# A change to a kernel

A Trainium2 kernel in raw Bass. Each change is traced through the code before it is run; then its result is given, and at the end why.

## The inputs

The reference program's inputs, by name, type and shape:

~~~text
x: float32 [4, 1024, 256]
ctx_1024: float32 [4, 154, 256]
g_xattn: float32 [1]
g_ffn: float32 [1]
L0_xattn_w_sim: float32 [768]
L0_xattn_b_sim: float32 [1]
L0_xattn_W_qv: float32 [1024, 256]
L0_xattn_b_qv: float32 [256]
L0_ffn_w_gate: float32 [768, 256]
L0_ffn_w_up: float32 [768, 256]
L0_ffn_w_down: float32 [256, 768]
~~~

## The kernel

This version passes the check below. Parts that the changes do not touch are left out, as marked.

~~~python
from contextlib import ExitStack
import concourse.bass as bass
from concourse import mybir
from concourse.alu_op_type import AluOpType as ALU
F32 = mybir.dt.float32
F32R = mybir.dt.float32r
F16 = mybir.dt.float16
BF16 = mybir.dt.bfloat16
I16 = mybir.dt.int16
U16 = mybir.dt.uint16
I32 = mybir.dt.int32
ACT = mybir.ActivationFunctionType
AX = mybir.AxisListType
RMAX = bass.bass_isa.ReduceOp.max
ds = bass.ds
P = 128
B, S, D = 4, 1024, 256
J = 154
JP = J // 2
FF = 768
KD = D // P
KF = FF // P
TOK = B * S
TB = S // P
NP = TB // 2
PT = 2 * P
HALF = TOK // 2
NU = 2 * KF
CH = 512
NC = TOK // CH
CD = 256
ND = TOK // CD
SLOTS = 4
QB = 32
NB = FF * D // P // QB
WE = FF * D // P
QMAX = 32767.0
EPS = 1e-12
LN_EPS = 1e-5
COLS = 320
W_SCALE = 2.0 ** 11
def build(nc, x, ctx, g_xattn, g_ffn, w_sim, b_sim, w_qv, b_qv, w_gate, w_up, w_down, out):
# ... lines 43 to 50 left out
    def place(where, name, shape, dt, size_of={F32: 4, F32R: 4, I32: 4, F16: 2, BF16: 2, I16: 2, U16: 2}):
        n = size_of[dt]
        for k in shape[1:]:
            n *= k
        at = where[0]
        where[0] += -(-n // 32) * 32
        assert where[0] <= where[1], (name, where)
        return nc.alloc_sbuf_tensor_at(name, shape, dt, offset=at)
# ... lines 59 to 75 left out
    hid = place(copy_of(r_hid), "hid", [P, KF, TOK], F32)
# ... lines 77 to 84 left out
    wuh = place(a, "wuh", [P, KD, FF], F16)
    wul = place(a, "wul", [P, KD, FF], F16)
# ... lines 87 to 93 left out
    au = place(a, "au", [P, 2, HALF], I16)
    pq = [place(a, "pq0", [P, HALF], I16), place(copy_of(r_wg), "pq1", [P, HALF], I16)]
    oq = place(copy_of(r_tmp), "oq", [P, 2, KF, CD], I16)
    a = copy_of(r_x)
    oh = place(a, "oh", [P, 2, KF, CD], F16)
    ol = place(a, "ol", [P, 2, KF, CD], F16)
    xo = place([r_wg[0], r_wu[1]], "xo", [P, SLOTS, CD // P, D], F32)
# ... lines 101 to 106 left out
    xa = place(a, "xa", [P, B * TB, D], F32)
    hT = place(a, "hT", [P, 2, KD, S], F32)
    hqT = place(a, "hqT", [P, 2, KD, S], F32)
    prT = place(a, "prT", [P, 2, KD, S], F32)
    h = place(a, "h", [P, 2, TB, D], F32)
# ... lines 112 to 119 stand in the diff
    aT = place(a, "aT", [JP, 3, 2, PT], F32)
    a = copy_of(r_wd)
    cbi = place(a, "cbi", [P, 2, J], F32)
# ... lines 123 to 150 left out
    c_sm, c_sa, c_pw, c_wt, c_dn = col(), col(), col(), col(), col(3)
# ... lines 152 to 154 left out
    c_su, c_ru, c_cu, c_sp, c_rp, c_cp = (col() for _ in range(6))
    c_ko, c_koq, c_so, c_ro, c_co, c_ft, c_fin = (col() for _ in range(7))
    ps = [nc.alloc_psum_tensor(f"ps{i}", [P, 4, 512], F32) for i in range(2)]
# ... lines 158 to 166 left out
    with ExitStack() as stack:
        def sem(name):
            return stack.enter_context(nc.semaphore(name))
        x0_in = [sem(f"x0_in{i}") for i in range(NP)]
        xr_in = [sem(f"xr_in{i}") for i in range(1, B)]
        cx_in = [sem(f"cx_in{i}") for i in range(B)]
        small_in, wsim_in, wqv_in = sem("small_in"), sem("wsim_in"), sem("wqv_in")
        wffn_in = [sem(f"wffn_in{i}") for i in range(3)]
        x1_out = sem("x1_out")
        xo_in = [sem(f"xo_in{i}") for i in range(SLOTS)]
        out_out = [sem(f"out_out{i}") for i in range(SLOTS)]
        iota_rdy, pid_ps, pid_rdy, ident_rdy, mhalf_rdy, ones_rdy, rows_ps, tanh_rdy, bs_rdy, w2b_rdy = map(
            sem, ("iota_rdy", "pid_ps", "pid_rdy", "ident_rdy", "mhalf_rdy", "ones_rdy", "rows_ps", "tanh_rdy", "bs_rdy", "w2b_rdy"))
        wcol_ps, wcol_rdy, txb_rdy = map(sem, ("wcol_ps", "wcol_rdy", "txb_rdy"))
        bn_done, mv_done, vp_done, rstd_rdy, nmr_rdy, hv_rdy, ha_norm_rdy, xb_rdy = map(
            sem, ("bn_done", "mv_done", "vp_done", "rstd_rdy", "nmr_rdy", "hv_rdy", "ha_norm_rdy", "xb_rdy"))
        cxT_ps, cxT_rdy, cbi_ps, cbi_rdy, cp_rdy = map(
            sem, ("cxT_ps", "cxT_rdy", "cbi_ps", "cbi_rdy", "cp_rdy"))
        hT_ps, hT_rdy, sc_ps, nm_rdy, exp_rdy, ri_rdy, a_rdy = map(
            sem, ("hT_ps", "hT_rdy", "sc_ps", "nm_rdy", "exp_rdy", "ri_rdy", "a_rdy"))
        at_ps, aT_rdy, hq_ps, hqT_rdy, pr_rdy = map(sem, ("at_ps", "aT_rdy", "hq_ps", "hqT_rdy", "pr_rdy"))
        m1_rdy, diag_rdy, m_ps, ngm_rdy, eb_rdy, ha_rdy, hp_rdy, hsum_rdy, hs_rdy, hc_ps, crs_rdy, hc_rdy, we_rdy = map(
            sem, ("m1_rdy", "diag_rdy", "m_ps", "ngm_rdy", "eb_rdy", "ha_rdy", "hp_rdy", "hsum_rdy", "hs_rdy", "hc_ps", "crs_rdy",
# ... lines 190 to 195 stand in the diff
        l_f_ps, l_x1_rdy, l_bn_done, l_mv_done, l_vp_done, l_rstd_rdy, l_y_rdy, l_yT_ps = map(
            sem, ("l_f_ps", "l_x1_rdy", "l_bn_done", "l_mv_done", "l_vp_done", "l_rstd_rdy", "l_y_rdy", "l_yT_ps"))
        loc_rdy, all_rdy, chain, scales = map(sem, ("loc_rdy", "all_rdy", "chain", "scales"))
# ... lines 199 to 205 stand in the diff
        oq0_rdy, oqs0_rdy, oh0_rdy, dnl_ps, finl_rdy, outl_out = map(
            sem, ("oq0_rdy", "oqs0_rdy", "oh0_rdy", "dnl_ps", "finl_rdy", "outl_out"))
        oqa_rdy, sgn_rdy, oqs_rdy, oh_rdy, os_rdy, dn_ps, fin_rdy = map(
            sem, ("oqa_rdy", "sgn_rdy", "oqs_rdy", "oh_rdy", "os_rdy", "dn_ps", "fin_rdy"))
        passed = sem("passed")
# ... lines 211 to 215 left out
        def bank_of(q):
            return slice(q * CH, (q + 1) * CH)
        def ps_half(hf):
            return ps[hf][:].rearrange("p a n -> p (a n)")
# ... lines 220 to 230 stand in the diff
            if m == 2:
                return (wdh, wdl)[low][:, 2 * q:2 * q + 2, :].rearrange("p k n -> p (k n)")
            return ((wgh, wgl), (wuh, wul))[m][low][:, :, q * D:(q + 1) * D]
# ... lines 234 to 239 left out
        def down_ps(par):
            return ps[0][:, par * (CD // P):(par + 1) * (CD // P), 0:D]
        def ge(eng, s, n):
            if not isinstance(n, int) or n > 0:
                eng.wait_ge(s, n)
# ... lines 245 to 252 left out
        def _(sp):
# ... lines 254 to 271 left out
            sp.wait_ge(x1_out, 16 * B)
            sp.wait_ge(unit_ps, 3 * NU)
            sp.wait_ge(o_rdy, NU + 1)
# ... lines 275 to 295 left out
        def _(pool):
            pool.memset(mhalf, -0.5).then_inc(mhalf_rdy, 1)
            def row_std(n):
                pool.wait_ge(vp_done, n + 1)
                q = slice((2 * n) % (2 * TB), (2 * n) % (2 * TB) + 2)
# ... lines 301 to 307 left out
                    pool.tensor_tensor(rstd2[:, t:t + 1], vp2[:, t:t + 1], mhalf[:, 0:1], ALU.pow).then_inc(l_rstd_rdy, 1)
            def weight_q(m, i):
                if i == 0:
# ... lines 311 to 321 stand in the diff
                for t in range(TB // 2, TB):
                    i_ = pool.tensor_scalar(h[:, par, t, :], h[:, par, t, :], eb[:, t:t + 1], 1.0, ALU.mult, ALU.mult)
                i_.then_inc(hp_rdy, 1)
            def row_pair(b):
                par = b % 2
                pool.wait_ge(hp_rdy, b + 1)
                pool.tensor_tensor(h[:, par, 4:6, :], h[:, par, 4:6, :], h[:, par, 6:8, :], ALU.add).then_inc(hsum_rdy, 1)
            def row_add(b):
                par = b % 2
                pool.wait_ge(ha_rdy, b + 1)
                pool.tensor_tensor(h[:, par, 0:2, :], h[:, par, 0:2, :], h[:, par, 2:4, :], ALU.add).then_inc(hsum_rdy, 1)
                pool.wait_ge(hsum_rdy, 3 * b + 2)
                pool.tensor_tensor(h[:, par, 0:2, :], h[:, par, 0:2, :], h[:, par, 4:6, :], ALU.add).then_inc(hsum_rdy, 1)
                pool.wait_ge(hsum_rdy, 3 * b + 3)
                pool.tensor_tensor(h[:, par, 0, :], h[:, par, 0, :], h[:, par, 1, :], ALU.add).then_inc(hs_rdy, 1)
            def bias_x(n):
                wait_h(pool, n)
                if n == 0:
                    pool.wait_ge(txb_rdy, 1)
                x_ = xa[:, 2 * n:2 * n + 2, :]
                pool.tensor_tensor(x_, x_, txb[:].unsqueeze(1).broadcast_to([P, 2, D]), ALU.add).then_inc(xb_rdy, 1)
# ... lines 343 to 345 left out
            for m in range(N + LAG):
                b, s = m // NP, m % NP
                if s == 3 and 4 <= m < N + 4:
                    for n in range(2):
# ... lines 350 to 370 stand in the diff
                pool.wait_ge(loc_rdy, n)
                pool.partition_all_reduce(c_all[:, n:n + 1], c_loc[:, n:n + 1], P, RMAX).then_inc(all_rdy, 1)
            def gate_int(u):
                pool.tensor_scalar(half_of(gq, u), half_of(hid, u), c_cg, 1.0, ALU.mult, ALU.mult).then_inc(gqp_rdy, 1)
            def sigmoid_int(u):
                pool.wait_ge(sig_rdy, u + 1)
                pool.wait_ge(p_rdy, u)
                pool.tensor_scalar(sq[0][:], half_of(hid, u), 65536.0, 1.0, ALU.mult, ALU.mult).then_inc(sqp_rdy, 1)
# ... lines 379 to 381 left out
            for u in range(2, NU, 2):
                sigmoid_int(u)
                if u + 3 < NU:
# ... lines 385 to 389 left out
        def _(pe):
# ... lines 391 to 415 left out
            def score(n):
                b, s, par = place_of(n)
                pe.wait_ge(hT_rdy, n + 1)
                pe.wait_ge(cp_rdy, b + 1)
                ge(pe, nm_rdy, n)
                if n in W_AT:
                    pe.wait_ge(wall_rdy, W_AT.index(n) + 1)
                for t in range(2):
                    q = slice(s * PT + t * P, s * PT + (t + 1) * P)
                    for d in range(KD):
                        mm = pe.matmul(s_bank[:, t * J:(t + 1) * J], hT[:, par, d, q], cp[:, par, d, :],
                                       start=d == 0, stop=d == KD - 1)
                mm.then_inc(sc_ps, 1)
# ... lines 429 to 436 left out
            def attend(n):
                b, s, par = place_of(n)
                pe.wait_ge(aT_rdy, n + 1)
                ge(pe, hqT_rdy, n)
# ... lines 441 to 444 left out
                mm.then_inc(hq_ps, 1)
            def project(n, largest_of=None):
                b, s, par = place_of(n)
                pe.wait_ge(pr_rdy, n + 1)
                ge(pe, x1_rdy, n - 1)
                for t in range(2):
                    q = slice(s * PT + t * P, s * PT + (t + 1) * P)
                    o_ = last_f(t) if n == L else f_bank[n % 2][:, t * D:(t + 1) * D]
                    for d in range(KD):
                        pe.matmul(o_, hqT[:, par, d, q], wv[:, KD + d, :], start=d == 0, stop=False)
                    for d in range(KD):
                        pe.matmul(o_, prT[:, par, d, q], wv[:, 2 * KD + d, :], start=False, stop=False)
                    for d in range(KD):
                        mm = pe.matmul(o_, hT[:, par, d, q], we[:, par, d, :], start=False, stop=d == KD - 1)
                    if t == 0 and largest_of is not None:
                        batch_max(largest_of)
                    if n == L:
                        mm.then_inc(l_f_ps, 1)
                if n < L:
                    mm.then_inc(f_ps, 1)
            def project_first(b):
# ... lines 466 to 469 left out
                ge(pe, x1_rdy, n - 1)
                for t in range(2):
                    q = slice(t * P, (t + 1) * P)
# ... lines 473 to 477 left out
            def project_rest(b):
                n, par = b * NP, b % 2
                pe.wait_ge(we_rdy, b + 1)
# ... lines 481 to 504 left out
            def batch_max(b):
                pe.wait_ge(diag_rdy, b + 1)
                pe.wait_ge(cbi_rdy, min(b + 2, B))
                pe.matmul(m_bank[:, 0:P], ones[:], diag[:], start=True, stop=True).then_inc(m_ps, 1)
            def batch_cols(b):
                pe.wait_ge(hs_rdy, b + 1)
                pe.wait_ge(cxT_rdy, min(b + 3, B))
                for d in range(KD):
                    pe.matmul(m_bank[:, HC + d:HC + d + 1], h[:, b % 2, 0, d * P:(d + 1) * P], ones[:, 0:1], start=True, stop=True)
                pe.matmul(m_bank[:, HC + KD:HC + KD + 1], ones[:], c_es, start=True, stop=True).then_inc(hc_ps, 1)
            def weight_max(m):
                pe.wait_ge(wdiag_rdy, m + 1)
                pe.wait_ge(nm_rdy, min(W_AT[m], N))
                pe.matmul(s_bank[:, 3 * P:4 * P], ones[:], wdiag[:], start=True, stop=True).then_inc(wm_ps, 1)
            def turn_w(i):
                m, q = TURNS[i]
# ... lines 521 to 526 stand in the diff
                elif i == 2:
                    pe.wait_ge(aT_rdy, N)
                else:
                    pe.wait_ge(wt_rdy, i - 2)
                for j in range(2):
                    for k in range(2):
                        at = (2 * q + j) * D + k * P if m < 2 else k * FF + (2 * q + j) * P
                        to = k * D + j * P if m < 2 else j * D + k * P
                        tr = pe.transpose(w_banks[q][:, to:to + P], wr[:, m, at:at + P], ident[:])
# ... lines 536 to 543 left out
            pe.matmul(f_bank[1][:, D:D + 3], ones[0:1, :], row[0:1, D:D + 3], start=True, stop=True).then_inc(rows_ps, 1)
            turn_context(0)
            pe.wait_ge(w2b_rdy, KD)
# ... lines 547 to 568 stand in the diff
                if LAG < m:
                    turn_y(m - LAG - 1)
                if s == 3 and b + 1 < B:
                    context_bias(b + 1)
                if LAG <= m and late:
                    project_rest(b - 1)
                if m in W_AT:
                    weight_max(W_AT.index(m))
                for i in TURN_AT.get(m, ()):
# ... lines 578 to 585 left out
            pe.wait_ge(hc_rdy, B)
            pe.matmul(m_bank[:, 0:P], ones[:], diag[:], start=True, stop=True).then_inc(ym_ps, 1)
            keep_warm(10)
            def hidden_unit(k, hf, wh, wl, done, first, bank_ps=None):
                pe.wait_ge(half_free[hf], k + 1 + done)
                for q in range(4):
                    c = 4 * hf + q
                    n = slice(c * CH, (c + 1) * CH)
                    for d in range(KD):
                        if first:
                            pe.wait_ge(xh0_rdy if c == 0 and d == 0 else xh_rdy, 1 if c == 0 else c + 1)
                        for w_ in (wh, wl):
                            pe.matmul(ps[hf][:, q, :], w_[:, d, ds(k * P, P)], xh[:, d, n],
                                      start=d == 0 and w_ is wh, stop=False)
                    if first:
                        pe.wait_ge(xq_rdy, c + 1)
                    for d in range(KD):
                        mm = pe.matmul(ps[hf][:, q, :], wh[:, d, ds(k * P, P)], xl[:, d, n],
                                       start=False, stop=d == KD - 1)
# ... lines 605 to 620 stand in the diff
                for low in (False, True):
                    if low:
                        pe.wait_ge(os_rdy, c + 1)
                    for t in range(CD // P):
                        q = slice(t * P, (t + 1) * P)
                        for k in range(KF):
                            for o_, w_ in ((ol, wdh),) if low else ((oh, wdh), (oh, wdl)):
                                mm = pe.matmul(down_ps(par)[:, t], o_[:, par, k, q], w_[:, k, :],
# ... lines 629 to 638 stand in the diff
                pe.wait_ge(os_rdy, 1)
                for t in range(CD // P):
                    for k in range(KF):
                        mm = pe.matmul(down_ps(0)[:, t], ol[:, 0, k, t * P:(t + 1) * P], wdh[:, k, :],
                                       start=False, stop=k == KF - 1)
                mm.then_inc(dn_ps, 1)
            def down_last():
                par = (ND - 1) % 2
                pe.wait_ge(oh_rdy, ND)
                pe.wait_ge(fin_rdy, ND - 2)
                for t in range(CD // P):
                    q = slice(t * P, (t + 1) * P)
                    for k in range(KF):
                        for w_ in (wdh, wdl):
                            pe.matmul(down_ps(par)[:, t], oh[:, par, k, q], w_[:, k, :], start=k == 0 and w_ is wdh, stop=False)
# ... lines 654 to 657 left out
            pe.wait_ge(half_free[0], 3 * KF + 1)
# ... lines 659 to 670 left out
        def _(act):
# ... lines 672 to 678 left out
            def norm_x(n):
# ... lines 680 to 682 left out
                for t in range(2 * s, 2 * s + 2):
                    c = par * TB + t
                    a_ = act.activation(h[:, par, t, :], xa[:, b * TB + t, :], ACT.Identity,
                                        bias=nmr[:, c:c + 1], scale=rstd[:, c:c + 1])
                a_.then_inc(ha_norm_rdy, 1)
            def turned_h(n):
# ... lines 689 to 691 left out
                act.activation(hT[:, par, :, s * PT:(s + 1) * PT], hT_bank.rearrange("p (d n) -> p d n", d=KD),
                               ACT.Copy).then_inc(hT_rdy, 1)
            def exps(n):
                b, s, par = place_of(n)
                act.wait_ge(nm_rdy, n + 1)
                for t in range(2):
                    c = par * TB + 2 * s + t
                    a_ = act.activation(sc[:, n % 3, t, :], sc[:, n % 3, t, :], ACT.Exp, bias=nm[:, c:c + 1], scale=-1.0,
                                        accum_out=rs[:, c:c + 1])
                a_.then_inc(exp_rdy, 1)
            def normed(n):
                b, s, par = place_of(n)
                act.wait_ge(ri_rdy, n + 1)
                for t in range(2):
                    c = par * TB + 2 * s + t
                    a_ = act.activation(sc[:, n % 3, t, :], sc[:, n % 3, t, :], ACT.Copy, scale=ri[:, c:c + 1])
                a_.then_inc(a_rdy, 1)
            def turned_a(n):
# ... lines 710 to 712 left out
                act.activation(aT[0:JP, n % 3, :, :],
                               a_bank[0:JP, :].rearrange("p (k n) -> p k n", k=2), ACT.Copy).then_inc(aT_rdy, 1)
            def attended(n):
                b, s, par = place_of(n)
                act.wait_ge(hq_ps, n + 1)
                ge(act, f_ps, n - 2 * NP + 1)
                act.activation(hqT[:, par, :, s * PT:(s + 1) * PT], hq_bank.rearrange("p (d n) -> p d n", d=KD),
                               ACT.Copy).then_inc(hqT_rdy, 1)
            def turned_y(n):
                act.wait_ge(yT_ps, n + 1)
                act.activation(yT[:, :, n * PT:(n + 1) * PT], y_bank.rearrange("p (d n) -> p d n", d=KD),
                               ACT.Copy).then_inc(yT_rdy, 1)
# ... lines 725 to 731 left out
            def turned_context(b):
                act.wait_ge(cxT_ps, b + 1)
                ge(act, cbi_ps, b)
                act.activation(cxT[:], m_bank[:, 0:2 * J].rearrange("p (d j) -> p d j", d=KD), ACT.Copy).then_inc(cxT_rdy, 1)
            def context_k(b):
                act.wait_ge(cxT_rdy, b + 1)
                ge(act, sc_ps, NP * (b - 1))
                for d in range(KD):
                    a_ = act.activation(cp[:, b % 2, d, :], cxT[:, d, :], ACT.Identity, bias=wcol[:, d:d + 1],
                                        scale=wcol[:, 2 * KD + d:2 * KD + d + 1])
                a_.then_inc(cp_rdy, 1)
            def batch_exp(b):
# ... lines 744 to 746 left out
                act.activation(eb, nm[:, c:c + TB], ACT.Exp, bias=c_ngm, scale=-1.0, accum_out=c_es).then_inc(eb_rdy, 1)
            def row_weigh(b):
                act.wait_ge(eb_rdy, b + 1)
                for t in range(TB // 2):
                    a_ = act.activation(h[:, b % 2, t, :], h[:, b % 2, t, :], ACT.Copy, scale=eb[:, t:t + 1])
                a_.then_inc(ha_rdy, 1)
            def weight_f(m):
                act.wait_ge(wqi_rdy, m + 1)
                act.activation(wr[:, m, :], wqi[:], ACT.Copy).then_inc(wqf_rdy, 1)
            def turned_w(i):
                m, q = TURNS[i]
                act.wait_ge(wt_ps, i + 1)
                act.activation(w_part(m, q, 0), w_seen(m, q), ACT.Copy).then_inc(wth_rdy, 1)
# ... lines 760 to 762 left out
            for m in range(N + LAG):
                b, s = m // NP, m % NP
                if m < N:
                    turned_h(m)
                if s == 3 and b + 1 < B:
# ... lines 768 to 773 stand in the diff
                    turned_a(m - 2)
                if 1 <= m <= N:
                    exps(m - 1)
                if NF <= m + 1 < N and s == 3:
                    norm_x(m + 1)
                if 3 <= m <= N + 2:
                    attended(m - 3)
                if 1 <= m <= N:
# ... lines 782 to 795 stand in the diff
            act.wait_ge(scales, 1)
            for d in range(KD):
                act.activation(xqi[:, 0, d], yT[:, d, 0:CH], ACT.Copy, scale=c_ix).then_inc(xqi0_rdy if d == 0 else xqi_rdy, 1)
            for c in range(1, NC):
                ge(act, xq_rdy, c - 1)
                act.activation(xqi[:, c % 2], yT[:, :, c * CH:(c + 1) * CH], ACT.Copy, scale=c_ix).then_inc(xqi_rdy, 1)
            act.wait_ge(x1_out, 16 * B)
            with act.Fori(0, KF - 1) as k:
                for hf in range(2):
                    act.wait_ge(unit_ps, k * 2 + hf + 1)
                    act.activation(unit(hid, k, hf), ps_half(hf), ACT.Copy).then_inc(half_free[hf], 1)
            act.preload_act_table(ACT.Sigmoid)
            act.wait_ge(gm_done, NU - 1)
            act.activation(half_of(hid, NU - 2), ps_half(0), ACT.Copy).then_inc(half_free[0], 1)
            for q in range(4):
                act.wait_ge(gm_done, NU + q)
                a_ = act.activation(half_of(hid, NU - 1)[:, bank_of(q)], ps[1][:, q, :], ACT.Copy)
            a_.then_inc(half_free[1], 1)
            act.wait_ge(scales, 2)
            def gate_int(u):
                act.activation(half_of(gq, u), half_of(hid, u), ACT.Copy, scale=c_cg).then_inc(gqa_rdy, 1)
            def gate_sigmoid(u):
# ... lines 818 to 824 left out
                act.activation(half_of(hid, u), half_of(gq, u), ACT.Sigmoid, scale=c_sg).then_inc(sig_rdy, 1)
            def gate_abs(u):
                ge(act, p_rdy, u - 1)
                act.activation(ag[:, u % 2, :], half_of(gq, u), ACT.Abs).then_inc(ag_rdy, 1)
            act.activation(ag[:, 0, :], half_of(hid, 0), ACT.Abs, scale=c_cg).then_inc(ag_rdy, 1)
# ... lines 830 to 835 left out
            def first_up(u):
                act.wait_ge(scales, 3)
                act.wait_ge(unit_ps, 2 * NU + u + 1)
                act.wait_ge(p_rdy, NU - 1 + u)
                act.activation(au[:, u, :], ps_half(u), ACT.Abs, scale=c_cu).then_inc(au_rdy, 1)
            def product_int(k, hf):
                ge(act, o_rdy, k * 2 + hf - 1)
                act.activation(pq[hf][:], unit(hid, k, hf), ACT.Copy, scale=c_cp).then_inc(pq_rdy, 1)
            def up_int(k, hf):
                act.wait_ge(unit_ps, 2 * NU + k * 2 + hf + 1)
                plain(act)
                act.activation(au[:, hf, :], ps_half(hf), ACT.Abs, scale=c_cu).then_inc(au_rdy, 1)
            first_up(0)
            act.wait_ge(scales, 4)
            act.activation(pq[0][:], half_of(hid, 0), ACT.Copy, scale=c_cp).then_inc(pq_rdy, 1)
            first_up(1)
            act.activation(pq[1][:], half_of(hid, 1), ACT.Copy, scale=c_cp).then_inc(pq_rdy, 1)
            with act.Fori(1, KF - 1) as k:
                for hf in range(2):
# ... lines 855 to 861 stand in the diff
                act.activation(au[:, 1, bank_of(q)], ps[1][:, q, :], ACT.Abs,
                               scale=c_cu).then_inc(aubank_rdy if q < 3 else au_rdy, 1)
            def gate_sign(c):
                sg = gq[:, :, ds(c * CD, CD)].bitcast(BF16)
                act.activation(sg, sg, ACT.Sign).then_inc(sgn_rdy, 1)
            act.wait_ge(half_free[0], 3 * KF + 1)
            gate_sign(0)
            gate_sign(1)
            act.wait_ge(scales, 5)
# ... lines 871 to 879 stand in the diff
            with act.Fori(1, ND // SLOTS - 1) as g:
                for i in range(SLOTS):
                    product_q(g * SLOTS + i, i % 2)
# ... lines 883 to 888 left out
        def _(dve):
            done = [0]
            def link(ins):
                done[0] += 1
                ins.then_inc(chain, 1)
                dve.wait_ge(chain, done[0])
# ... lines 895 to 921 left out
            def scored(n):
                b, s, par = place_of(n)
                dve.wait_ge(sc_ps, n + 1)
                if s == 0:
                    dve.wait_ge(cbi_rdy, b + 1)
                ge(dve, at_ps, n - 2)
                for t in range(2):
                    c = par * TB + 2 * s + t
                    i_ = dve.tensor_tensor_reduce(sc[:, n % 3, t, :], s_bank[:, t * J:(t + 1) * J], cbi[:, par, :], -1.0,
                                                  3.4e38, ALU.add, ALU.min, nm[:, c:c + 1])
                i_.then_inc(nm_rdy, 1)
            def normed(n):
                b, s, par = place_of(n)
                c = par * TB + 2 * s
                dve.wait_ge(exp_rdy, n + 1)
                dve.reciprocal(ri[:, c:c + 2], rs[:, c:c + 2]).then_inc(ri_rdy, 1)
# ... lines 938 to 968 left out
            def last_y():
                dve.wait_ge(xb_rdy, N)
                def last_stats(t):
# ... lines 972 to 975 left out
                    dve.wait_ge(l_x1_rdy if t == 0 else x1_rdy, 1 if t == 0 else N)
# ... lines 977 to 1000 left out
            def batch_max(b):
                c = (b % 2) * TB
                dve.wait_ge(nm_rdy, b * NP + NP)
                dve.tensor_reduce(c_m1, nm[:, c:c + TB], AX.X, ALU.min).then_inc(m1_rdy, 1)
                dve.wait_ge(m1_rdy, b + 1)
                dve.tensor_scalar(diag[:], ident[:], c_m1, None, ALU.mult).then_inc(diag_rdy, 1)
            def batch_shift(b):
                dve.wait_ge(m_ps, b + 1)
                dve.tensor_reduce(c_ngm, m_bank[:, 0:P], AX.X, ALU.min).then_inc(ngm_rdy, 1)
            def summary(b):
                dve.wait_ge(hc_ps, b + 1)
                dve.reciprocal(c_rs, m_bank[:, HC + KD:HC + KD + 1]).then_inc(crs_rdy, 1)
                dve.wait_ge(crs_rdy, b + 1)
                dve.tensor_scalar(c_hc, m_bank[:, HC:HC + KD], c_rs, None, ALU.mult).then_inc(hc_rdy, 1)
                dve.wait_ge(hc_rdy, b + 1)
                ge(dve, f_ps, NP * (b - 1))
                if b == 0:
                    dve.wait_ge(wqv_in, 16)
                for d in range(KD):
# ... lines 1020 to 1046 stand in the diff
            def weight_part(i):
                m, q = TURNS[i]
                dve.wait_ge(wth_rdy, i + 1)
# ... lines 1050 to 1078 left out
            stats(3)
            norm_x(2)
            dve.wait_ge(tanh_rdy, 1)
# ... lines 1082 to 1090 stand in the diff
                    norm_x(m + 1)
                if NF <= m + 1 < N:
# ... lines 1093 to 1129 stand in the diff
                for i in TURN_AT.get(m, ()):
                    if i < 8:
                        weight_part(i)
            last_y()
            def largest(n, counts, m):
                dve.wait_ge(*counts)
                dve.tensor_reduce(c_loc[:, n:n + 1], m, AX.X, ALU.max).then_inc(loc_rdy, 1)
# ... lines 1137 to 1139 left out
            dve.wait_ge(ym_done, N)
            link(dve.tensor_reduce(c_loc[:, 0:1], ymx, AX.X, ALU.max))
            dve.tensor_scalar(diag[:], ident[:], c_loc[:, 0:1], None, ALU.mult).then_inc(ydiag_rdy, 1)
            dve.wait_ge(ym_ps, 1)
            link(dve.tensor_reduce(c_all[:, 0:1], m_bank[:, 0:P], AX.X, ALU.max))
            link(dve.tensor_scalar(c_sx, c_all[:, 0:1], 1.0 / QMAX, EPS, ALU.mult, ALU.max))
            dve.reciprocal(c_ix, c_sx).then_inc(scales, 1)
            weight_part(8)
            dve.wait_ge(yT_rdy, N)
# ... lines 1149 to 1173 left out
            dve.wait_ge(unit_ps, NU - 1)
            dve.tensor_reduce(gmx[:, NU - 2:NU - 1], ps_half(0), AX.X, ALU.max, apply_absolute_value=True).then_inc(gm_done, 1)
            for q in range(4):
                dve.wait_ge(gbank_ps if q < 3 else unit_ps, q + 1 if q < 3 else NU)
# ... lines 1178 to 1186 left out
            dve.tensor_scalar(half_of(gq, 0), half_of(hid, 0), c_cg, None, ALU.mult).then_inc(gqv_rdy, 1)
# ... lines 1188 to 1219 left out
            def product_sign(u):
                k, hf = u // 2, u % 2
                g_ = gq[:, k, hf * HALF:(hf + 1) * HALF]
                dve.wait_ge(au_rdy, u + 1)
                dve.tensor_tensor(g_.bitcast(BF16), g_, ps_half(hf), ALU.mult).then_inc(half_free[hf], 1)
            def product_max(u):
                k, hf = u // 2, u % 2
                dve.wait_ge(au_rdy, u + 1)
# ... lines 1228 to 1230 left out
            def last_product_max(part):
                n = slice(part * HALF // 2, (part + 1) * HALF // 2)
                dve.wait_ge(pq_rdy, NU)
                dve.wait_ge(aubank_rdy if part == 0 else au_rdy, 2 if part == 0 else NU)
                if part == 1:
                    dve.wait_ge(aubank_rdy, 3)
                dve.tensor_tensor_reduce(half_of(hid, NU - 1)[:, n], pq[1][:, n], au[:, 1, n], 1.0, 0.0,
                                         ALU.mult, ALU.max, omx[:, NU - 1 + part:NU + part]).then_inc(o_rdy, 1)
# ... lines 1239 to 1254 left out
            dve.tensor_scalar(c_co, c_ro, c_ko, None, ALU.mult).then_inc(scales, 1)
            link(dve.tensor_scalar(c_fin, c_so, c_ft, None, ALU.mult))
            dve.wait_ge(half_free[0], 3 * KF + 1)
            def last_product_sign(part):
                at = part * HALF // 2
                g_ = gq[:, KF - 1, HALF + at:HALF + at + HALF // 2]
                dve.wait_ge(au_rdy, NU)
                dve.tensor_tensor(g_.bitcast(BF16), g_, ps[1][:, 2 * part:2 * part + 2, :].rearrange("p a n -> p (a n)"),
                                  ALU.mult)
            def signed(c, par):
                sg = gq[:, :, ds(c * CD, CD)].bitcast(BF16)
                dve.wait_ge(oqa_rdy, c + 1)
                dve.wait_ge(sgn_rdy, c + 1)
                dve.tensor_tensor(oq[:, par], oq[:, par], sg, ALU.mult).then_inc(oqs_rdy, 1)
                dve.wait_ge(oqs_rdy, c + 1)
                ge(dve, dn_ps, c - 1)
                dve.tensor_copy(oh[:, par], oq[:, par]).then_inc(oh_rdy, 1)
                dve.wait_ge(oh_rdy, c + 1)
                dve.tensor_tensor(ol[:, par], oq[:, par], oh[:, par], ALU.subtract).then_inc(os_rdy, 1)
            def final(g, i):
                dve.wait_ge(dn_ps, g * SLOTS + i + 1)
                dve.wait_ge(xo_in[i], g * 16 + 16)
                y_ = xo[:, i]
                dve.scalar_tensor_tensor(y_, down_ps(i % 2), c_fin, y_, ALU.mult, ALU.add).then_inc(fin_rdy, 1)
# ... lines 1279 to 1292 stand in the diff
                i = SLOTS - 1
                dve.wait_ge(xo_in[i], 16 * (ND // SLOTS))
                for t in range(CD // P):
# ... lines 1296 to 1331 left out
~~~

## The check

Each version is built for the chip and then run in the instruction-level simulator with its race detector on. The run must end, and the outputs must be finite and agree with the reference within bounds. A version can fail by a data race, a semaphore race, a deadlock, NaN or inf, wrong values, a read of memory that it has not written, or a refusal by the build. The simulator fills memory that was never written with NaN and refuses most reads of bytes that still belong to an earlier tile.

## Change 1, to the kernel above

~~~diff
--- before.py
+++ after.py
@@ -112,8 +112,8 @@
     a = copy_of(r_x)
     wr = place(a, "wr", [P, 3, WE], F32)
     wqi = place(a, "wqi", [P, WE], I16)
-    wsc = place(a, "wsc", [P, NB], F32)
-    wri = place(a, "wri", [P, NB], F32)
+    wsc = place(a, "wsc", [P, 2, NB], F32)
+    wri = place(a, "wri", [P, 2, NB], F32)
     cx01 = place(a, "cx01", [JP, 2, 2, D], F32)
     cx23 = place(copy_of(r_wg), "cx23", [JP, 2, 2, D], F32)
     cx = [cx01[:, 0], cx01[:, 1], cx23[:, 0], cx23[:, 1]]
@@ -190,6 +190,7 @@
                   "hc_rdy", "we_rdy"))
         f_ps, x1_rdy, bn2_done, mv2_done, vp2_done, rstd2_rdy, y_rdy, ym_done, yT_ps, yT_rdy = map(
             sem, ("f_ps", "x1_rdy", "bn2_done", "mv2_done", "vp2_done", "rstd2_rdy", "y_rdy", "ym_done", "yT_ps", "yT_rdy"))
+        uchain = sem("uchain")
         wchain, wall_rdy, wdiag_rdy, wm_ps, wri_rdy, wq_rdy, wqi_rdy, wqf_rdy, wn_rdy, wt_ps, wth_rdy, wt_rdy = map(
             sem, ("wchain", "wall_rdy", "wdiag_rdy", "wm_ps", "wri_rdy", "wq_rdy", "wqi_rdy", "wqf_rdy", "wn_rdy", "wt_ps", "wth_rdy", "wt_rdy"))
         ydiag_rdy, ym_ps = sem("ydiag_rdy"), sem("ym_ps")
@@ -199,7 +200,7 @@
         xqi0_rdy, xqi_rdy, xh0_rdy, xh_rdy, xq_rdy, unit_ps, gm_done = map(
             sem, ("xqi0_rdy", "xqi_rdy", "xh0_rdy", "xh_rdy", "xq_rdy", "unit_ps", "gm_done"))
         half_free = [sem("half0_free"), sem("half1_free")]
-        gbank_ps, ubank_ps, aubank_rdy = map(sem, ("gbank_ps", "ubank_ps", "aubank_rdy"))
+        gbank_ps, ubank0_ps, ubank_ps, aubank_rdy = map(sem, ("gbank_ps", "ubank0_ps", "ubank_ps", "aubank_rdy"))
         gqv_rdy, gqa_rdy, gqp_rdy, sqv_rdy, sqp_rdy = map(sem, ("gqv_rdy", "gqa_rdy", "gqp_rdy", "sqv_rdy", "sqp_rdy"))
         ag_rdy, sig_rdy, p_rdy, pq_rdy, au_rdy, o_rdy = map(
             sem, ("ag_rdy", "sig_rdy", "p_rdy", "pq_rdy", "au_rdy", "o_rdy"))
@@ -220,11 +221,14 @@
         LAG = 7
         N = B * NP
         W_AT = [10, 14, 17]
+        SCALES_AT = [9, 13, 15]
+        VALUES_AT = [12, 16, 18]
+        NORMS_AT = [12, 18, 19]
         NF = 2 * NP
-        WARM = 22
+        WARM = 24
         HC = P + D
-        TURNS = [(1, 0), (1, 1), (1, 2), (0, 0), (0, 1), (0, 2), (2, 0), (2, 1), (2, 2)]
-        TURN_AT = {17: (0,), 19: (1, 2), 20: (3, 4, 5), 21: (6, 7, 8)}
+        TURNS = [(0, 0), (0, 1), (0, 2), (1, 0), (1, 1), (1, 2), (2, 0), (2, 1), (2, 2)]
+        TURN_AT = {19: (0, 1, 2), 20: (3, 4, 5), 21: (6, 7, 8)}
         L = N - 1
         w_banks = [hT_bank, s_bank, a_bank]
         def w_part(m, q, low):
@@ -311,11 +315,11 @@
                     pool.wait_ge(wri_rdy, m + 1)
                 n = slice(i * NB // 2, (i + 1) * NB // 2)
                 wm = wr[:, m, :].rearrange("p (n k) -> p n k", k=QB)[:, n, :]
-                pool.tensor_tensor(wm, wm, wri[:, n].unsqueeze(2).broadcast_to([P, NB // 2, QB]), ALU.mult).then_inc(wq_rdy, 1)
+                pool.tensor_tensor(wm, wm, wri[:, m % 2, n].unsqueeze(2).broadcast_to([P, NB // 2, QB]), ALU.mult).then_inc(wq_rdy, 1)
             def weight_n(m):
                 pool.wait_ge(wqf_rdy, m + 1)
                 wm = wr[:, m, :].rearrange("p (n k) -> p n k", k=QB)
-                pool.tensor_tensor(wm, wm, wsc[:].unsqueeze(2).broadcast_to([P, NB, QB]), ALU.mult).then_inc(wn_rdy, 1)
+                pool.tensor_tensor(wm, wm, wsc[:, m % 2].unsqueeze(2).broadcast_to([P, NB, QB]), ALU.mult).then_inc(wn_rdy, 1)
             def row_weigh(b):
                 par = b % 2
                 pool.wait_ge(eb_rdy, b + 1)
@@ -350,21 +354,27 @@
                         bias_x(m - 5 + n)
                 if s == 1 and 1 <= b <= B:
                     row_weigh(b - 1)
+                if m == N:
+                    for n in range(2):
+                        bias_x(m - 4 + n)
+                if m == N + 1:
+                    row_pair(b - 1)
+                    row_add(b - 1)
                 if LAG <= m < L + LAG:
                     y_std(m - LAG)
-                if s == 1 and 1 <= b <= B:
+                if s == 1 and 1 <= b < B:
                     row_pair(b - 1)
-                if s == 2 and 1 <= b <= B:
+                if s == 2 and 1 <= b < B:
                     row_add(b - 1)
                 if 1 <= m and m + 3 < N:
                     row_std(m + 3)
-                if s == 0 and 4 <= m < N + 4:
+                if s == 0 and 4 <= m < N:
                     for n in range(2):
                         bias_x(m - 4 + n)
                 for i in range(3):
-                    if m in (W_AT[i], W_AT[i] + 1):
-                        weight_q(i, m - W_AT[i])
-                    if m == W_AT[i] + 2:
+                    if m in (SCALES_AT[i] + 1, SCALES_AT[i] + 2):
+                        weight_q(i, m - SCALES_AT[i] - 1)
+                    if m == NORMS_AT[i]:
                         weight_n(i)
             y_std_last()
             def over_all(n):
@@ -521,6 +531,7 @@
                 pe.wait_ge(wn_rdy, m + 1)
                 if i == 0:
                     pe.wait_ge(hT_rdy, N)
+                    pe.wait_ge(hq_ps, N)
                 elif i == 1:
                     pe.wait_ge(nm_rdy, N)
                     pe.wait_ge(wall_rdy, 3)
@@ -547,22 +558,28 @@
             context_bias(0)
             for m in range(N + LAG):
                 b, s = m // NP, m % NP
-                late = s == 3
+                late = s == 3 and b < B
+                if m == N:
+                    score(m - 1)
+                if m == N + 1:
+                    batch_max(b - 1)
+                if m == N + 2:
+                    batch_cols(b - 1)
                 if LAG <= m and not late:
-                    project(m - LAG, b - 1 if s == 1 and b <= B else None)
+                    project(m - LAG, b - 1 if s == 1 and b < B else None)
                 if LAG <= m and late:
                     project_first(b - 1)
                 if m < N:
                     turn_h(m)
                 if s == 3 and b + 1 < B:
                     turn_context(b + 1)
-                if 1 <= m <= N:
+                if 1 <= m < N:
                     score(m - 1)
                 if 2 <= m <= N + 1:
                     turn_a(m - 2)
                 if s == 1 and b == 1:
                     batch_max(b - 1)
-                if s == 3 and 1 <= b <= B:
+                if s == 3 and 1 <= b < B:
                     batch_cols(b - 1)
                 if 3 <= m <= N + 2:
                     attend(m - 3)
@@ -605,16 +622,16 @@
                     if bank_ps is not None and q < 3:
                         mm.then_inc(bank_ps, 1)
                 mm.then_inc(unit_ps, 1)
-            def hidden(wh, wl, done, first, bank_ps):
+            def hidden(wh, wl, done, first, bank_ps, bank0_ps=None):
                 with pe.Fori(0, KF - 1) as k:
                     for hf in range(2):
                         hidden_unit(k, hf, wh, wl, done, first)
-                hidden_unit(KF - 1, 0, wh, wl, done, first)
+                hidden_unit(KF - 1, 0, wh, wl, done, first, bank0_ps)
                 hidden_unit(KF - 1, 1, wh, wl, done, first, bank_ps)
             pe.wait_ge(wt_rdy, 9)
             hidden(wgh, wgl, 0, True, gbank_ps)
             hidden(wuh, wul, KF, False, None)
-            hidden(wuh, wul, 2 * KF, False, ubank_ps)
+            hidden(wuh, wul, 2 * KF, False, ubank_ps, ubank0_ps)
             def down(c, par):
                 pe.wait_ge(oh_rdy, c + 1)
                 ge(pe, fin_rdy, c - 1)
@@ -629,10 +646,10 @@
                                                start=not low and k == 0 and w_ is wdh, stop=low and k == KF - 1)
                 mm.then_inc(dn_ps, 1)
             def down_first():
-                for g in range(2):
-                    pe.wait_ge(oh0_rdy if g == 0 else oh_rdy, 1)
+                for g in range(3):
+                    pe.wait_ge(oh0_rdy if g < 2 else oh_rdy, g + 1 if g < 2 else 1)
                     for t in range(CD // P):
-                        for k in range(g * KF // 2, (g + 1) * KF // 2):
+                        for k in range(2 * g, 2 * g + 2):
                             for w_ in (wdh, wdl):
                                 pe.matmul(down_ps(0)[:, t], oh[:, 0, k, t * P:(t + 1) * P], w_[:, k, :],
                                           start=k == 0 and w_ is wdh, stop=False)
@@ -768,6 +785,8 @@
                     turned_context(b + 1)
                 if s == 1 and 1 < b <= B:
                     batch_exp(b - 1)
+                if m == N + 1:
+                    row_weigh(b - 1)
                 if NF <= m + 1 < N and s < 3:
                     norm_x(m + 1)
                 if 2 <= m <= N + 1:
@@ -782,14 +801,14 @@
                     normed(m - 1)
                 if s == 1 and b == 1:
                     batch_exp(b - 1)
-                if s == 1 and 1 <= b <= B:
+                if s == 1 and 1 <= b < B:
                     row_weigh(b - 1)
                 if LAG < m:
                     turned_y(m - LAG - 1)
                 if s == 3 and b + 1 < B:
                     context_k(b + 1)
-                if m - 2 in W_AT:
-                    weight_f(W_AT.index(m - 2))
+                if m in VALUES_AT:
+                    weight_f(VALUES_AT.index(m))
                 for i in TURN_AT.get(m, ()):
                     turned_w(i)
             turned_y_last()
@@ -855,7 +874,10 @@
                     product_int(k, hf)
                     up_int(k, hf)
             product_int(KF - 1, 0)
-            up_int(KF - 1, 0)
+            for q in range(4):
+                act.wait_ge(ubank0_ps if q < 3 else unit_ps, q + 1 if q < 3 else 3 * NU - 1)
+                a_ = act.activation(au[:, 0, bank_of(q)], ps[0][:, q, :], ACT.Abs, scale=c_cu)
+            a_.then_inc(au_rdy, 1)
             product_int(KF - 1, 1)
             for q in range(4):
                 act.wait_ge(ubank_ps if q < 3 else unit_ps, q + 1 if q < 3 else 3 * NU)
@@ -871,9 +893,9 @@
             def product_q(c, par):
                 ge(act, os_rdy, c - 1)
                 act.activation(oq[:, par], hid[:, :, ds(c * CD, CD)], ACT.Copy, scale=c_co).then_inc(oqa_rdy, 1)
-            for g in range(2):
-                k = slice(g * KF // 2, (g + 1) * KF // 2)
-                act.activation(oq[:, 0, k], hid[:, k, 0:CD], ACT.Copy, scale=c_co).then_inc(oq0_rdy if g == 0 else oqa_rdy, 1)
+            for g in range(3):
+                k = slice(2 * g, 2 * g + 2)
+                act.activation(oq[:, 0, k], hid[:, k, 0:CD], ACT.Copy, scale=c_co).then_inc(oq0_rdy if g < 2 else oqa_rdy, 1)
             for i in range(1, SLOTS):
                 product_q(i, i % 2)
                 gate_sign(i + 1)
@@ -1020,27 +1042,32 @@
                     i_ = dve.scalar_tensor_tensor(we[:, b % 2, d, :], wv[:, 3 * KD + d, :], c_hc[:, d:d + 1], wv[:, d, :],
                                                   ALU.mult, ALU.add)
                 i_.then_inc(we_rdy, 1)
-            WL = 6
-            def wlink(m, i, ins):
+            WS, WU = 3, 3
+            def wlink(i, ins):
                 ins.then_inc(wchain, 1)
-                dve.wait_ge(wchain, m * WL + i + 1)
+                dve.wait_ge(wchain, i + 1)
+            def ulink(i, ins):
+                ins.then_inc(uchain, 1)
+                dve.wait_ge(uchain, i + 1)
             def weight_scales(m):
                 dve.wait_ge(wffn_in[m], 16)
-                ge(dve, wn_rdy, m)
-                wlink(m, 0, dve.tensor_reduce(wsc[:], wr[:, m, :].rearrange("p (n k) -> p n k", k=QB),
+                ge(dve, wn_rdy, m - 1)
+                ws, wi = wsc[:, m % 2], wri[:, m % 2]
+                wlink(WS * m, dve.tensor_reduce(ws, wr[:, m, :].rearrange("p (n k) -> p n k", k=QB),
                                               AX.X, ALU.max, apply_absolute_value=True))
-                wlink(m, 1, dve.tensor_scalar(wsc[:], wsc[:], 1.0 / 7.0, EPS, ALU.mult, ALU.max))
-                wlink(m, 2, dve.tensor_reduce(c_sm, wsc[:], AX.X, ALU.max))
+                wlink(WS * m + 1, dve.tensor_scalar(ws, ws, 1.0 / 7.0, EPS, ALU.mult, ALU.max))
+                wlink(WS * m + 2, dve.tensor_reduce(c_sm, ws, AX.X, ALU.max))
+                ge(dve, wm_ps, m)
                 dve.tensor_scalar(wdiag[:], ident[:], c_sm, None, ALU.mult).then_inc(wdiag_rdy, 1)
-                dve.reciprocal(wri[:], wsc[:]).then_inc(wri_rdy, 1)
+                dve.reciprocal(wi, ws).then_inc(wri_rdy, 1)
             def weight_unit(m):
                 dve.wait_ge(wm_ps, m + 1)
                 dve.tensor_reduce(c_sa, s_bank[:, 3 * P:4 * P], AX.X, ALU.max).then_inc(wall_rdy, 1)
                 dve.wait_ge(wall_rdy, m + 1)
-                wlink(m, 3, dve.tensor_scalar(c_pw.bitcast(I32), c_sa.bitcast(I32), 0x7F800000, None, ALU.bitwise_and))
-                wlink(m, 4, dve.reciprocal(c_wt, c_pw))
+                ulink(WU * m, dve.tensor_scalar(c_pw.bitcast(I32), c_sa.bitcast(I32), 0x7F800000, None, ALU.bitwise_and))
+                ulink(WU * m + 1, dve.reciprocal(c_wt, c_pw))
                 dve.tensor_scalar(c_dn[:, m:m + 1], c_pw, 1.0 / W_SCALE, None, ALU.mult)
-                wlink(m, 5, dve.tensor_scalar(wsc[:], wsc[:], c_wt, W_SCALE, ALU.mult, ALU.mult))
+                ulink(WU * m + 2, dve.tensor_scalar(wsc[:, m % 2], wsc[:, m % 2], c_wt, W_SCALE, ALU.mult, ALU.mult))
             def weight_values(m):
                 dve.wait_ge(wq_rdy, 2 * m + 2)
                 dve.tensor_scalar(wqi[:], wr[:, m, :], 7.0, -8.0, ALU.min, ALU.max).then_inc(wqi_rdy, 1)
@@ -1082,9 +1109,17 @@
             dve.tensor_scalar(txb[:], f_bank[1][:, 0:D], c_tx, None, ALU.mult).then_inc(txb_rdy, 1)
             for m in range(N + LAG - 1):
                 b, s = m // NP, m % NP
-                late = s == 3
+                late = s == 3 and b < B
+                if m == N + 1:
+                    batch_shift(b - 1)
                 if 4 <= m <= N + 3:
                     attended(m - 4)
+                if m == N:
+                    scored(m - 1)
+                    batch_max(b - 1)
+                    normed(m - 1)
+                if m == N + 2:
+                    summary(b - 1)
                 if m == 0:
                     norm_x(3)
                 if 3 <= m and m + 1 < NF:
@@ -1093,37 +1128,37 @@
                     row_shift(m + 1)
                 if s == 0 and 1 <= b < B:
                     context_bias(b)
-                if s == 1 and 1 < b <= B:
+                if s == 1 and 1 < b < B:
                     batch_shift(b - 1)
-                if s == 0 and LAG < m:
+                if s == 0 and LAG < m <= N:
                     norm_x1(m - LAG - 1)
                     max_y(m - LAG - 1)
                 if LAG <= m and not late:
                     residual(m - LAG)
-                if 1 <= m <= N:
+                if 1 <= m < N:
                     scored(m - 1)
-                if s == 0 and 1 <= b <= B:
+                if s == 0 and 1 <= b < B:
                     batch_max(b - 1)
                 if 1 <= m and m + 3 < N:
                     if s == 1:
                         dve.wait_ge(xr_in[b], 16)
                     stats(m + 3)
-                if 1 <= m <= N:
+                if 1 <= m < N:
                     normed(m - 1)
                 if s == 1 and b == 1:
                     batch_shift(b - 1)
                 if LAG <= m and not late:
                     norm_x1(m - LAG)
-                if s == 3 and 1 <= b <= B:
+                if s == 3 and 1 <= b < B:
                     summary(b - 1)
                 if LAG <= m and not late:
                     max_y(m - LAG)
                 for i in range(3):
-                    if m == W_AT[i] - 1:
+                    if m == SCALES_AT[i]:
                         weight_scales(i)
                     if m == W_AT[i]:
                         weight_unit(i)
-                    if m == W_AT[i] + 2:
+                    if m == VALUES_AT[i]:
                         weight_values(i)
                 if LAG <= m and late:
                     residual(m - LAG)
@@ -1279,14 +1314,15 @@
             def signed_first():
                 sg = gq[:, :, 0:CD].bitcast(BF16)
                 dve.wait_ge(sgn_rdy, 1)
-                for g in range(2):
-                    k = slice(g * KF // 2, (g + 1) * KF // 2)
-                    dve.wait_ge(oq0_rdy if g == 0 else oqa_rdy, 1)
-                    done_ = oqs0_rdy if g == 0 else oqs_rdy
+                for g in range(3):
+                    k = slice(2 * g, 2 * g + 2)
+                    n = g + 1 if g < 2 else 1
+                    dve.wait_ge(oq0_rdy if g < 2 else oqa_rdy, n)
+                    done_ = oqs0_rdy if g < 2 else oqs_rdy
                     dve.tensor_tensor(oq[:, 0, k], oq[:, 0, k], sg[:, k], ALU.mult).then_inc(done_, 1)
-                    dve.wait_ge(done_, 1)
-                    dve.tensor_copy(oh[:, 0, k], oq[:, 0, k]).then_inc(oh0_rdy if g == 0 else oh_rdy, 1)
-                dve.wait_ge(oh0_rdy, 1)
+                    dve.wait_ge(done_, n)
+                    dve.tensor_copy(oh[:, 0, k], oq[:, 0, k]).then_inc(oh0_rdy if g < 2 else oh_rdy, 1)
+                dve.wait_ge(oh0_rdy, 2)
                 dve.wait_ge(oh_rdy, 1)
                 dve.tensor_tensor(ol[:, 0], oq[:, 0], oh[:, 0], ALU.subtract).then_inc(os_rdy, 1)
             def final_last():
~~~

### Trace

1. Hunks in order (N=16, NP=4, B=4, LAG=7, L=15, NB=48, KF=6, NU=12).
- `wsc`, `wri` become [P,2,NB].
- New semaphores `uchain`, `ubank0_ps`.
- New SCALES_AT, VALUES_AT, NORMS_AT; WARM 24; TURNS reordered; TURN_AT at 19, 20, 21.
- Pool `weight_q`/`weight_n` index slot `m % 2`.
- Pool loop: `bias_x(12,13)` early at m=16; `row_pair(3)`, `row_add(3)` at m=17; weight steps moved.
- PE `turn_w(0)` also waits `hq_ps` 16.
- PE loop: `late` only for b<4; `score(15)`, `batch_max(3)`, `batch_cols(3)` open m=16, 17, 18.
- `hidden`: per-bank `ubank0_ps` on unit 10 of pass three.
- `down_first`: three k-groups, `oh0_rdy` to 2.
- ACT loop: `row_weigh(3)` early at m=17; `weight_f` at VALUES_AT.
- ACT: `up_int(5,0)` replaced by four bank reads of `ps[0]` into `au[:,0]`.
- ACT `oq[:,0]` in three groups.
- DVE: `wchain`/`uchain` split, `wn_rdy` wait m-1, new `wm_ps` wait.
- DVE loop: `late` as on PE; batch-3 steps moved; `summary(3)` at m=18.
- `signed_first` in three groups.

2. Space. Each of `wsc`, `wri` grows from 192 to 384 bytes, 384 in all. The bound of `r_x` is left out, so no total can be checked against it.

3. Weight chains. `wchain` gets three increments per `weight_scales` (m=9, 13, 15), with waits 1–3, 4–6, 7–9. `uchain` does the same at 10, 14, 17. Each increment is followed by its own wait, so the counts are unambiguous.

4. `wsc`/`wri` slots. Can `weight_scales(2)` at m=15 overwrite slot 0 under a reader? `weight_n(0)` reads `wsc[:,0]` at Pool m=12, and `ge(dve, wn_rdy, 1)` covers it. `weight_q(0,·)` reads `wri[:,0]` at m=10, 11, and DVE passed `wq_rdy` 2 at m=12. Slot 1 is used once. `weight_n(m)` waits `wqf_rdy`, which follows `wqi_rdy` from `weight_values(m)` at 12, 16, 18. Those come after the linked last write of `weight_unit(m)` at 10, 14, 17. `wdiag` is rewritten only behind `ge(dve, wm_ps, m)`.

5. `wqi` is single, and the old `wn_rdy` m wait is gone. `weight_values(1)` at m=16 follows `wn_rdy` 1 at m=15, hence `weight_f(0)`. `weight_values(2)` at m=18 must follow `weight_f(1)` at ACT m=16. `summary(3)` earlier in m=18 waits `hc_ps` 4. That comes through `hs_rdy` 4 and `ha_rdy` 4 from ACT `row_weigh(3)` at m=17, behind `weight_f(1)` in a queue that the Trainium skill, "PSUM — Partial Sum Buffer", calls strict FIFO. This chain orders the overwrite.

6. Progress at m=16–18.
- m=16: PE `score(15)` needs `hT_rdy` 16 and `nm_rdy` 15, both from m=15. DVE `normed(15)` needs `exp_rdy` 16. ACT gives it after `turned_a(14)`, which hangs on PE `turn_a(14)` after `project(9)`: `pr_rdy` 10 (DVE m=13), `x1_rdy` 8 (m=14).
- m=17: PE `batch_max(3)` needs `diag_rdy` 4 (DVE m=16). Then come `batch_shift(3)`, `batch_exp(3)`, both `row_weigh(3)`, `row_pair`, `row_add`, giving `hs_rdy` 4. `y_std(10)` follows them on Pool, and DVE needs it only after `batch_shift(3)`.
- m=18: `batch_cols(3)`, then `summary(3)`.
No printed wait points backwards. `bias_x` runs 0,1 | 2,3 | … | 12,13 at m=16 | 14,15 at m=19, sixteen in order.

7. `m_bank`. `batch_max(3)` on PE follows `diag_rdy` 4, issued after `summary(2)` at DVE m=15. `batch_cols(3)` follows `hs_rdy` 4, which descends from `eb_rdy` 4; the wait of `batch_exp` on `batch_shift` is left out. The printed part shows no overlap.

8. `we` for batch 3. `summary(b)` writes `we[:, b % 2, d, :]` and ends with `i_.then_inc(we_rdy, 1)`. Its write-after-read side holds: `ge(dve, f_ps, NP * (b - 1))` is 8 for b=3, covering n=4..7. The read side was `pe.wait_ge(we_rdy, b + 1)` in `project_rest`.
- m=7, 11, 15: `late` is true and `project_rest(0..2)` wait `we_rdy` 1, 2, 3.
- m=19: b=4, so `late` is false. PE runs `project(12, None)`, and `project_rest(3)` never runs, so the wait for `we_rdy` 4 goes with it.
`project(12)` has b=3, par=1 and reads `we[:, par, d, :]`. Its only waits are `pr_rdy` 13 and `x1_rdy` 11. By the counts of the passing code (`pr_rdy` n+1, `attended(m - 4)`), `pr_rdy` 13 is DVE `attended(12)` at m=16. `x1_rdy` 11 is `residual(10)` at m=17. Both precede `summary(3)` at DVE m=18.

9. Does an earlier PE wait close the gap? PE at m=18 runs:
- `batch_cols(3)`: `hs_rdy` 4 and `cxT_rdy` 4, which lie upstream of `summary(3)`.
- `project(11)`: `pr_rdy` 12, `x1_rdy` 10.
- `attend(15)`: `aT_rdy` 16 and `hqT_rdy` 15, both from ACT m=17.
- `turn_y(10)`: its lines are left out; its producer `norm_x1(10)` sits at DVE m=17.
No `weight_max` or turn falls at m=18, and at m=19 `project(12)` is first. So after `hc_ps` 4, DVE writes `we[:,1]` while PE runs on to matmuls reading it. No printed line orders the two. The bytes hold batch 1's values, so they are written memory, and the fault is an unordered write and read on every schedule.

10. Trips 19–22 otherwise. `project(12)` increments `f_ps` since 12<15. DVE runs `residual(12)`, `norm_x1(12)`, `max_y(12)` at m=19, and the m=20 catch-up is dropped by `m <= N`, so each runs once.

11. Turns. i=0 at m=19 needs `wn_rdy` 1, `hT_rdy` 16 and `hq_ps` 16, the last given by `attend(15)` at m=18. i=3..5 need `wn_rdy` 2 (Pool m=18), and i=6..8 need 3 (Pool m=19, after `wqf_rdy` 3 at ACT m=18). All are reachable. The placement of `wgh`/`wgl` is left out.

12. Bank reads of `ps[0]`. `ubank0_ps` reaches 1, 2, 3 after banks 0–2, and `unit_ps` 24+11 = 35 = 3·NU−1 after bank 3. ACT reads bank q while PE writes bank q+1, a different bank. `au[:,0]` was last read by `product_max(8)`, covered by `o_rdy` 9 in `product_int(5,0)`. `au_rdy` still becomes 11 once, before `product_sign(10)` reads `ps[0]`. The dropped `plain(act)` is defined in lines left out.

13. Three groups. k = 0:2, 2:4, 4:6 on ACT, DVE and PE alike. `oq0_rdy`, `oqs0_rdy`, `oh0_rdy` go 1, 2 with waits 1, 2, and the third group uses the main semaphores at 1. `start` fires at k=0 for t=0, 1, in banks 0 and 1 separately. `ol` waits `oh0_rdy` 2 and `oh_rdy` 1, which covers all six k.

14. Weighing. No build refusal or deadlock follows from the printed lines. The one certain fault is step 9: `project(12)` reads `we[:,1]` without `we_rdy` 4, against the writes of `summary(3)`. Wrong values could follow but would show later than the race report. The forecast is a data race on `we`.

Verdict before the run: it fails with a data race (chance of passing: 8 in 100).

### Result

The version failed with a data race.

~~~text
RaceCondition: Single-core race (core 0)
READ(we_74) without proper synchronization with prior op WRITE(we_74) which is DVE instruction #377, but this READ is only synchronized with DVE instructions through #367.
Prior Instruction I-3584 : DVE TensorScalarPtr wait:S[f_ps]>=8 out=[dt.float32@we_74_set+512:[[1024, 128], [1, 256]]] in=[dt.float32@wv_73_set+1536:[[2048, 128], [1, 256]], dt.float32@cols_50_set+225:[[320, 128], [1, 1]], dt.float32@wv_73_set:[[2048, 128], [1, 256]]] op0=AluOpType.mult reverse0=False op1=AluOpType.add reverse1=False apply_transpose=False is_tensor_scalar_addr=False is_scalar_tensor_tensor=True is_tensor_tensor_scan=False negate_second_output=False 
Current Instruction I-1178 :  PE Matmult out=[dt.float32@ps1_set+1024:[[2048, 128], [1, 256]]] in=[dt.float32@we_74_set+512:[[1024, 128], [1, 256]], dt.float32@hT_76_set+2048:[[4096, 128], [1, 128]]] start_tensor_calc=False stop_tensor_calc=False tile_size=(128, 128) tile_position=(0, 0) 
~~~

## Trying a fix

Step 9, with step 8, found this fault: the WRITE is `summary(3)` on DVE (`f_ps` >= 8, `we` offset 512), the READ a PE matmul of `project(12)`. The wait for `we_rdy` 4 went with `project_rest(3)`. One wait before `project(12)` supplies it and also covers `project(13)` to `project(15)`.

~~~diff
--- before.py
+++ after.py
@@ -566,4 +566,6 @@
                 if m == N + 2:
                     batch_cols(b - 1)
+                if m == N + 3:
+                    pe.wait_ge(we_rdy, b)
                 if LAG <= m and not late:
                     project(m - LAG, b - 1 if s == 1 and b < B else None)
~~~

At m=19, b is 4, so PE waits for `we_rdy` 4 before `project(12)`. `summary(3)` sits at DVE m=18 and needs only `hc_ps` 4, given at PE m=18, and `f_ps` 8, so the wait closes no cycle. The count rises once per batch. What remains is a second fault that the race hid: the placement of `wgh` and `wgl`, the left-out `plain(act)`, or the order of `wqi`. A pass is likely. Chance of passing: 77 in 100.

The patched version passed the check.

The pass confirms that the missing wait was the fault and that no second fault showed; the patched version was not run on a chip. The patch cures it but gives up an overlap: the four `hqT` and `prT` matmuls of `project(12)` at t=0 wait too. A wait inside `project`, before its `we` matmuls, would spare them. The forecast's "needs only" omits DVE's own `crs_rdy` and `hc_rdy` waits.

## Why change 1 failed

The rule is from the Trainium skill, "Trainium Architecture — The Big Picture": engines run independently and only semaphores order them. Before the change, `pe.wait_ge(we_rdy, b + 1)` in `project_rest` protected the first reads of each batch's `we`, and the later `project` calls of that batch followed it on PE. A chip has the same hazard (not run): PE could multiply by the batch-1 values still in slot 1.

The trace in hindsight. Steps 8 and 9 decided it, and both hold against the message and the run. Step 8 inferred the increments of `pr_rdy` and `x1_rdy` from left-out lines, and step 9 did the same for `turn_y`.

Steps 2, 7, 11 and 12 left open the `r_x` bound, the `batch_exp` wait, the `wgh` placement and the dropped `plain(act)`. The patched version differs from the failing one only by the added wait, so these are settled for the check, not for the chip.

To carry over. When a changed loop condition sends a trip through a different function, list the waits of the function that no longer runs, and check that every producer of the buffers which the new one reads is still ordered before those reads, by a wait in it, by an earlier wait on the same engine or through a chain of waits.
